# A change to a kernel

A Trainium2 kernel in raw Bass. Each change is traced through the code before it is run; then its result is given, and at the end why.

## The inputs

From the reference program:

~~~python
kernel_name = 'mk_decoder_postln_d4_seqx_r4_945b3a'
~~~

The reference program's inputs, by name, type and shape:

~~~text
x: float32 [16, 128, 256]
ctx_1024: float32 [16, 128, 256]
L0_attn_qkv_w: float32 [256, 768]
L0_attn_qkv_b: float32 [768]
L0_attn_out_w: float32 [256, 256]
L0_attn_out_b: float32 [256]
L0_attn_proj: float32 [16, 16, 64]
L0_xattn_Wq: float32 [256, 256]
L0_xattn_Wk: float32 [256, 256]
L0_xattn_Wv: float32 [256, 256]
L0_ffn_ln1_w: float32 [256]
L0_ffn_ln1_b: float32 [256]
L0_ffn_in_proj_w: float32 [768, 256]
L0_ffn_in_proj_b: float32 [768]
L0_ffn_out_proj_w: float32 [256, 256]
L0_ffn_out_proj_b: float32 [256]
L0_ffn_ln2_w: float32 [256]
L0_ffn_ln2_b: float32 [256]
L0_ffn_router_w: float32 [8, 256]
L0_ffn_w1: float32 [8, 256, 512]
L0_ffn_w2: float32 [8, 512, 256]
L1_attn_norm_w: float32 [256]
L1_attn_Wq: float32 [256, 256]
L1_attn_Wk: float32 [256, 128]
L1_attn_Wv: float32 [256, 128]
L1_attn_Wo: float32 [256, 256]
L1_attn_gate: float32 []
L1_attn_log_temperature: float32 []
L1_xattn_w: float32 [1, 1, 256]
L1_xattn_u: float32 [1, 1, 256]
L1_ffn_wr: float32 [256]
L1_ffn_br: float32 []
L1_ffn_W1: float32 [8, 256, 1024]
L1_ffn_b1: float32 [8, 1024]
L1_ffn_W2: float32 [8, 1024, 256]
L1_ffn_b2: float32 [8, 256]
L2_attn_qkv_w: float32 [256, 768]
L2_attn_c1: float32 []
L2_attn_c2: float32 []
L2_attn_conv1_w: float32 [4, 1, 3]
L2_attn_gn_g: float32 [4]
L2_attn_gn_b: float32 [4]
L2_attn_conv2_w: float32 [1, 4, 3]
L2_attn_conv2_b: float32 [1]
L2_attn_ch_w1: float32 [256, 64]
L2_attn_ch_b1: float32 [64]
L2_attn_ch_w2: float32 [64, 256]
L2_attn_ch_b2: float32 [256]
L2_attn_proj_w: float32 [256, 256]
L2_attn_proj_b: float32 [256]
L2_xattn_Wq: float32 [256, 256]
L2_xattn_bq: float32 [256]
L2_xattn_Wk: float32 [256, 256]
L2_xattn_bk: float32 [256]
L2_xattn_Wv: float32 [256, 256]
L2_xattn_bv: float32 [256]
L2_xattn_Wo: float32 [256, 256]
L2_xattn_bo: float32 [256]
L2_ffn_router_w: float32 [8, 256]
L2_ffn_router_bias: float32 [8]
L2_ffn_sw1: float32 [256, 512]
L2_ffn_sw3: float32 [256, 512]
L2_ffn_sw2: float32 [512, 256]
L2_ffn_ew1: float32 [8, 256, 256]
L2_ffn_ew2: float32 [8, 256, 256]
L3_attn_in_proj_w: float32 [1024, 256]
L3_attn_conv_w: float32 [512, 1, 4]
L3_attn_conv_b: float32 [512]
L3_attn_x_proj_w: float32 [544, 512]
L3_attn_dt_proj_w: float32 [512, 512]
L3_attn_dt_proj_b: float32 [512]
L3_attn_A_log: float32 [512, 16]
L3_attn_D: float32 [512]
L3_attn_out_proj_w: float32 [256, 512]
L3_ffn_k0: bool [512, 1024]
L3_ffn_k1: bool [1024, 1024]
L3_ffn_k2: bool [1024, 256]
L3_ffn_s0: float32 []
L3_ffn_s1: float32 []
L3_ffn_s2: float32 []
~~~

## The kernel

This version passes the check below. Parts that the changes do not touch are left out, as marked.

~~~python
from contextlib import ExitStack
import concourse.bass as bass
from concourse import mybir
F32 = mybir.dt.float32
BF16 = mybir.dt.bfloat16
I32 = mybir.dt.int32
U8 = mybir.dt.uint8
ALU = mybir.AluOpType
ACT = mybir.ActivationFunctionType
AX_X = mybir.AxisListType.X
P = 128
NB = 4
D = 256
# ... lines 14 to 21 left out
EXPERTS = 8
SEQUENCES = 16
GROUPS = 4
ROWS = SEQUENCES * P
# ... lines 26 to 28 left out
SPARE_ROWS = tile_count(2) * TILE
PAIR_DONE = [2, 2, 4, 4]
class Chain:
    def __init__(self, eng, sem):
        self.eng, self.sem, self.n = eng, sem, 0
    def step(self, ins):
        self.n += 1
        ins.then_inc(self.sem, 1)
    def settle(self):
        self.eng.wait_ge(self.sem, self.n)
# ... lines 39 to 41 left out
class Net:
    def __init__(self, nc, cx, params, cols, consts):
        self.nc, self.cx, self.params, self.cols = nc, cx, params, cols
        def sb(name, shape, dt=F32):
            return cx.enter_context(nc.sbuf_tensor(name, shape, dt))
        self.x_all = sb("x_tokens", [P, SEQUENCES, D])
        self.xT_all = sb("x_features", [P, GROUPS, FT, T])
        self.ctx_room = [sb(f"ctx_tokens{i}", [P, NB, D]) for i in range(2)]
        self.r = sb("residual_sum", [P, NB, D])
        self.stats = sb("ln_stats", [P, NB, 6])
        self.mv = sb("ln_mean_var", [P, NB, 2])
        self.var = sb("ln_var_eps", [P, NB])
        self.rvar = sb("ln_inverse_var", [P, NB])
        self.rstd = sb("ln_rstd", [P, NB])
# ... lines 56 to 58 left out
        self.ident = sb("identity", [P, P])
# ... lines 60 to 65 left out
        self.before = sb("earlier_expert", [P, EXPERTS * EXPERTS])
# ... lines 67 to 69 left out
        self.tile_no = sb("tile_numbers", [P, tile_count(2)])
        self.later_block = sb("not_first_block", [P, EXPERTS * SEQUENCES])
# ... lines 72 to 79 stand in the diff
        self.xT = self.xT_all[:, g, :, :]
        self.ctxT = self.ctxT_all[:, g, :, :]
        self.ctx = self.ctx_room[g % 2]
        self.group = g
    def scratch(self, sub):
# ... lines 85 to 91 stand in the diff
        self.nc.all_engine_barrier(sems_to_clear=range(min(nums), max(nums) + 1))
    def weights(self, sub):
        self.stage = sub
        room, at = PLACES[sub]
# ... lines 96 to 104 left out
def transposes(pe, net, src, banks, done, src_ready=None, before=0):
# ... lines 106 to 112 left out
def project(pe, out, w, src, m, start=True, stop=True):
    k = w.shape[1]
    for f in range(k):
        mm = pe.matmul(out, w[:, f, m * P:(m + 1) * P], src[:, f, :], start=start and f == 0,
                       stop=stop and f == k - 1)
# ... lines 118 to 121 left out
        mm = pe.matmul(out, srcT[:, f, seq(b)], w[:, f, :], start=start and f == 0,
                       stop=stop and f == k - 1)
# ... lines 124 to 126 left out
class Finish:
    def __init__(self, net, signals, banks=(0, 1)):
        self.net, self.banks = net, banks
        self.var_ready, self.rstd_ready, self.x_ready, self.xT_in_psum = signals
    def run_dve(self, dve, chain, add, g=0):
        net, nc = self.net, self.net.nc
# ... lines 133 to 147 left out
    def run_act(self, act, g=0):
        net, nc = self.net, self.net.nc
# ... lines 150 to 156 left out
    def run_pe(self, pe, g=0):
        net = self.net
        if net.turn_next:
            if g:
                pe.wait_ge(net.xT_taken, 2 * g)
            transposes(pe, net, net.x, self.banks, self.xT_in_psum, self.x_ready, NB * g)
def load_table(net, func):
    net.table_loads += 1
    at = net.table_loads % 8
# ... lines 166 to 176 left out
    for _ in range(3):
        chain(nc.vector.tensor_tensor(room, out, out, ALU.mult))
        chain(nc.vector.scalar_tensor_tensor(out=room, in0=room, scalar=-0.5, in1=of, op0=ALU.mult, op1=ALU.mult))
        chain(nc.vector.scalar_tensor_tensor(out=out, in0=room, scalar=1.5, in1=out, op0=ALU.add, op1=ALU.mult))
class Norms:
    def __init__(self, net, sb, name, rstd_ready):
        self.net, self.rstd_ready = net, rstd_ready
        self.stats, self.mv = sb(name + "_stats", [P, SEQUENCES, 6]), sb(name + "_mean_var", [P, SEQUENCES, 2])
        self.var, self.rstd, self.room = (sb(name + n, [P, SEQUENCES]) for n in ("_var", "_rstd", "_room"))
    def take(self, chain, n, src):
        chain.step(self.net.nc.vector.bn_stats(self.stats[:, n, :], src))
    def root(self, chain, g):
        nc, of = self.net.nc, slice(NB * g, NB * (g + 1))
# ... lines 190 to 196 left out
    def normalise(self, engine, wait, n, out, src, done):
        wait(self.rstd_ready, n // NB + 1)
        engine.tensor_scalar(out, src, self.mv[:, n, 0:1], self.rstd[:, n:n + 1], ALU.subtract,
                             ALU.mult).then_inc(done, 1)
class Heads16:
    SIDE = (5, 6, 7)
    STEPS = SEQUENCES + 5
    def __init__(self, net, sub, signals, masked, scale, first, pieces, by_act, steps=STEPS):
        self.STEPS = steps
        self.net, self.masked, self.scale, self.first, self.pieces = net, masked, scale, first, pieces
# ... lines 207 to 216 left out
        sb = net.scratch(sub)
# ... lines 218 to 230 left out
    def run_pool(self):
        nc, more = self.net.nc, self.values[1]
        nc.gpsimd.memset(more[:, :, :, DH], 1.0).then_inc(self.ones_ready, 1)
        nc.gpsimd.memset(more[:, :, :, DH + 1:SLOT], 0.0).then_inc(self.ones_ready, 1)
# ... lines 235 to 254 left out
        net, done = self.net, 0
# ... lines 256 to 310 left out
    def run_act(self, act, take, rest=None):
# ... lines 312 to 335 left out
    def run_dve(self, dve, chain, take, rest, between=None):
        net, nc = self.net, self.net.nc
# ... lines 338 to 392 left out
        mm = pe.matmul(out[0:EXPERTS, :], router[:, f, :], xT[:, f, :], start=f == 0, stop=f == FT - 1)
# ... lines 394 to 396 left out
        mm = pe.transpose(out[:, b * EXPERTS:(b + 1) * EXPERTS], rows[0:EXPERTS, seq(b)],
                          net.ident[0:EXPERTS, 0:EXPERTS])
# ... lines 399 to 401 left out
    kind, of = (("x", g - 2), ("c", g - 1), ("y", g - 1), ("", -1))[b]
# ... lines 403 to 407 left out
    def __init__(self, net, sb):
        self.net = net
        self.decay, self.bonus = sb("decay", [P, FT]), sb("bonus", [P, FT])
        self.decays = sb("decays", [P, FT, NB * PAD])
        self.ek, self.ekv = sb("exp_k", [P, NB, PAD]), sb("exp_k_v", [P, NB, PAD])
        self.scans = sb("scans", [P, 4, NB, PAD])
        self.out = sb("quotient", [P, T])
# ... lines 415 to 425 left out
    def run_sp(self, sp, n):
        g, f = divmod(n, FT)
        sp.wait_ge(self.out_ready, n - self.units[0] + 1)
        sp.dma_start(self.net.wkv[g][:, f * T:(f + 1) * T], self.out[:]).then_inc(self.net.wkv_stored, 16)
# ... lines 430 to 461 left out
        data = src[:].rearrange("p b t -> p (b t)")
        mult = self.decays[:, n % FT, :]
# ... lines 464 to 473 left out
        nc, f, at = self.net.nc, n % FT, n - self.units[0]
# ... lines 475 to 502 left out
    def __init__(self, net, banks, signals, order, by_act):
        self.net, self.banks, self.by_act = net, banks, by_act
        self.filled, self.taken_act, self.taken_dve = signals
        self.number = {p: n for n, p in enumerate(order)}
        self.act_upto, self.dve_upto = [], []
        for p in order:
            self.act_upto.append((self.act_upto or [0])[-1] + by_act(p))
            self.dve_upto.append((self.dve_upto or [0])[-1] + (not by_act(p)))
# ... lines 511 to 538 left out
        of = (("x", (k - 8) // 2), ("y", (k - 4) // 2)) if k % 2 == 0 else (("v", k // 2 + 1), ("c", (k - 3) // 2))
# ... lines 540 to 544 left out
        sb = net.scratch(sub)
# ... lines 546 to 786 left out
        added, rstd_ready, x_ready, dve_steps = sig[14:18]
# ... lines 788 to 801 left out
                def store(g):
                    sp.wait_ge(x_ready, NB * (g + 1))
                    net.store_group(sp, g)
# ... lines 805 to 826 left out
                def take(src, kind, g, i):
                    if kind == "k":
                        return nc.scalar.activation(heads.kT[g % 2][:, i, :], src, ACT.Relu,
                                                    bias=w["one_rows"][:, 0:1])
                    return nc.scalar.activation(heads.qT[g % 2][:, i, :], src, ACT.Relu)
# ... lines 832 to 838 left out
                def take(src, kind, g, i):
                    return nc.vector.tensor_scalar(heads.v_heads(g, i),
                                                   src.rearrange("p (b h d) -> p b h d", b=2, h=NH),
                                                   0.0, None, ALU.max)
# ... lines 843 to 874 left out
        h_root, h_ready, xb_ready, x1_ready, base_ready, rstd_ready, x_ready, dve_steps = sig[14:22]
# ... lines 876 to 878 left out
        route = net.routing
# ... lines 880 to 887 left out
        sb = net.scratch(sub)
# ... lines 889 to 892 left out
        before, after = Norms(net, sb, "h", h_root), Norms(net, sb, "x", rstd_ready)
# ... lines 894 to 898 left out
            def _(sp):
                prefetch(sp)
# ... lines 901 to 1075 left out
    shape = [P, n, EXPERTS, EXPERTS]
# ... lines 1077 to 1094 left out
class Routing:
    def __init__(self, net, sb, name, top_k):
        self.net, self.top_k, self.cols = net, top_k, EXPERT_COLS[name]
        self.tiles = tile_count(top_k)
# ... lines 1099 to 1102 left out
        self.slot = [sb(f"slot{k}", [P, SEQUENCES]) for k in range(top_k)]
        self.slot_no = [sb(f"slot_number{k}", [P, SEQUENCES], I32) for k in range(top_k)]
        self.weight = [sb(f"slot_gate{k}", [P, SEQUENCES]) for k in range(top_k)]
# ... lines 1106 to 1116 left out
        self.rounds = {}
# ... lines 1118 to 1131 left out
        mm = pe.matmul(bank[:, 0:n], self.net.ones[:], flat(self.sofar[:, of, :]), start=False, stop=True)
# ... lines 1133 to 1135 left out
    def take_dve(self, bank, of):
        nc, m = self.net.nc, of.stop - of.start
        ins = nc.vector.tensor_tensor(self.rank[:, of, :],
                                      bank[:, 0:m * EXPERTS].rearrange("p (b e) -> p b e", b=m),
                                      self.net.slot0[:].unsqueeze(1).broadcast_to([P, m, EXPERTS]), ALU.add)
        if of.stop == SEQUENCES:
            ins = nc.vector.tensor_copy(self.counts[:], bank[:, m * EXPERTS:(m + 1) * EXPERTS])
        return ins
# ... lines 1144 to 1167 left out
    def table_dve(self, chain):
        net, nc = self.net, self.net.nc
# ... lines 1170 to 1177 left out
        shape = [P, self.tiles, EXPERTS]
# ... lines 1179 to 1192 left out
        net, nc = self.net, self.net.nc
# ... lines 1194 to 1201 left out
class Sparse:
    XT, HIDDEN, OUT = (0, 1), (2, 3, 4, 7), (5, 6)
    def __init__(self, net, sub, name, signals, routing, n_hidden, func, rooms, scale=None, bias=False):
        top_k = routing.top_k
        self.net, self.name, self.top_k, self.n, self.func = net, name, top_k, n_hidden, func
        self.rooms, self.x_rooms, self.scale, self.bias = rooms, min(rooms, 4), scale, bias
        self.tiles = tile_count(top_k)
        (self.xT_in_psum, self.xT_ready, self.hidden_in_psum, self.hidden_ready, self.out_in_psum,
         self.out_ready) = signals[4:10]
        self.stored, self.x_loaded, self.w_loaded = signals[10:12], signals[12:16], signals[16:16 + rooms]
        self.scattered, self.gathered = net.scattered, net.gathered
        self.rows_moved = routing.rows_moved
        self.cols = EXPERT_COLS[name]
        self.slot_no, self.weight, self.table = routing.slot_no, routing.weight, routing.table
        sb = net.scratch(sub)
        self.xt = [sb(f"tile_x{i}", [P, 2, D]) for i in range(self.x_rooms)]
        room = sb("tile_weights", [P, max(rooms * self.cols, top_k * SEQUENCES * D)])
        self.w = [room[:, i * self.cols:(i + 1) * self.cols] for i in range(rooms)]
        self.rows = [tiles(room[:, k * SEQUENCES * D:(k + 1) * SEQUENCES * D], SEQUENCES) for k in range(top_k)]
# ... lines 1221 to 1228 left out
        at = 2 * self.n * D + m
        return self.w[t % self.rooms][:, at:at + 1]
    def b2(self, t):
        at = 2 * self.n * D + self.n
# ... lines 1233 to 1239 stand in the diff
            if t >= self.x_rooms:
# ... lines 1241 to 1245 left out
        def load_w(t):
# ... lines 1247 to 1251 left out
            sp.dma_start(self.w[t % self.rooms],
                         net.params[self.name + "_experts"][:, bass.ds(at, self.cols)]).then_inc(
# ... lines 1254 to 1261 left out
        prefetch(sp)
        for t in range(self.tiles):
            if t + early < self.tiles:
                load_x(t + early)
# ... lines 1266 to 1275 stand in the diff
                    self.rows[k][:, b, :], None, net.slots_dram,
                    bass.IndirectOffsetOnAxis(ap=self.slot_no[k][:, b:b + 1], axis=0)).then_inc(
                        self.gathered[b // NB], 16)
    def run_pe(self, pe):
        net, units = self.net, self.n // 2
# ... lines 1281 to 1319 left out
    def run_act(self, act):
        net, units = self.net, self.n // 2
# ... lines 1322 to 1335 left out
    def run_dve(self, dve):
        net, nc = self.net, self.net.nc
# ... lines 1338 to 1350 left out
        for t in range(self.tiles):
# ... lines 1352 to 1354 left out
            if t >= 2:
                dve.wait_ge(self.stored[t % 2], 16 * (t // 2))
            bank = net.banks[self.OUT[t % 2]].rearrange("p (j d) -> p j d", j=2)
            if self.bias:
                ins = nc.vector.tensor_tensor(self.y[t % 2][:], bank,
# ... lines 1360 to 1363 left out
    def add(self, dve, chain, g, base):
        net, nc = self.net, self.net.nc
        dve.wait_ge(self.gathered[g], 16 * NB * (self.rows_moved + self.top_k))
        def of(b):
            n = g * NB + b
            if self.top_k == 1:
                return nc.vector.tensor_tensor(net.r[:, b, :], base[:, n, :], self.rows[0][:, n, :], ALU.add)
            chain(nc.vector.scalar_tensor_tensor(
                out=net.r[:, b, :], in0=self.rows[0][:, n, :], scalar=self.weight[0][:, n:n + 1],
                in1=base[:, n, :], op0=ALU.mult, op1=ALU.add))
            return nc.vector.scalar_tensor_tensor(
# ... lines 1375 to 1435 stand in the diff
        for kind in members:
            for n in range(kind.start, kind.stop):
                chain.step(nc.vector.bn_aggr(self.mv[:, r, n, :], self.stats[:, r, n, :]))
        chain.settle()
        for kind in members:
# ... lines 1441 to 1444 left out
            else:
                chain(ts(self.var[:, r, kind], var[:, kind], EPS, None, ALU.add))
        of = slice(members[0].start, members[-1].stop)
        inverse_root_dve(self.net, chain, self.rstd[:, r, of], self.var[:, r, of], self.room[:, r, of])
        chain(nc.vector.scalar_tensor_tensor(out=self.shift[:, r, of], in0=mean[:, of], scalar=-1.0,
# ... lines 1450 to 1460 stand in the diff
    wq, wkv, wo = (tiles(w[n], FT) for n in ("wq", "wkv", "wo"))
    with ExitStack() as sub:
        sb = net.scratch(sub)
        temp = sb("temperature", [P, 1])
        squares = sb("squares", [P, NB, 6, HD])
        length, inverse, room = (sb(n, [P, NB, 6]) for n in ("square_sum", "inverse_length", "root_room"))
# ... lines 1467 to 1476 left out
        (hT_in_psum, hT_ready, qkv_in_psum, squares_ready, reduced, v_ready, ones_ready, unit_ready, unitT_in_psum,
         unitT_ready, scores_ready, max_ready, neg_ready, negT_in_psum, negT_ready, shifted_ready, exp_ready,
# ... lines 1479 to 1484 stand in the diff
        route.begin(route_signals)
        keys, octave, fl, above = (sb(n, [P, SEQUENCES]) for n in ("keys", "octave", "floor", "above"))
        whole = sb("whole", [P, SEQUENCES], I32)
        ROUNDS, COUNT = (slice(0, 4), slice(4, 8), slice(8, 16)), 7
        turns = Turns(net, sb, rstd_ready)
# ... lines 1490 to 1492 left out
        def x_of(g):
            return net.x_all[:, NB * g:NB * (g + 1), :]
        with nc.Block() as block:
            @block.sync
            def _(sp):
                prefetch(sp)
                for g in range(GROUPS):
                    sp.wait_ge(qkv_in_psum, NB * (g + 1))
                    sp.wait_ge(net.wkv_stored, 16 * GROUPS * FT)
                    sp.dma_start(net.xT_all[:, g, :, :].rearrange("p f t -> p (f t)"),
                                 net.wkv[g]).then_inc(wkv_loaded[g], 16)
            @block.tensor
# ... lines 1505 to 1511 stand in the diff
                        pe.wait_ge(cT_ready, 2 * (g - 1))
                    for f in range(FT):
                        for b in range(NB):
                            mm = pe.transpose(net.banks[HT[f]][:, seq(b)], x_of(g)[:, b, f * P:(f + 1) * P],
# ... lines 1516 to 1535 left out
                def four(u, lhs_tile, rhs_tile, mask, done, shift):
# ... lines 1537 to 1547 left out
                    for a in range(4):
                        b, i = 2 * u + a // 2, a % 2
                        for j in range(2):
                            rows = slice(HD * j, HD * (j + 1))
# ... lines 1552 to 1634 left out
            def _(act):
# ... lines 1636 to 1674 left out
                def normalise(g, i, kind, done):
                    turns.wait(act, i)
                    for b in range(NB):
                        nc.scalar.activation(x_of(g)[:, b, :], x_of(g)[:, b, :], ACT.Identity,
                                             scale=turns.scale(i, kind, b),
                                             bias=turns.bias(i, kind, b)).then_inc(done, 1)
                def sigmoid(g):
                    act.wait_ge(x1_ready, NB * (g + 1))
# ... lines 1683 to 1693 stand in the diff
                        take_x(g + 1)
                        take_qkv(g + 1)
# ... lines 1696 to 1701 left out
                    if g:
# ... lines 1703 to 1708 stand in the diff
                normalise(GROUPS - 1, GROUPS + 1, turns.LN2, x2_ready)
            @block.vector
# ... lines 1711 to 1718 stand in the diff
                    for b in range(NB):
                        dve.wait_ge(squares_ready, NB * g + b + 1)
                        nc.vector.reduce_sum(length[:, b, :], squares[:, b, :, :], AX_X).then_inc(reduced, 1)
                    dve.wait_ge(reduced, NB * (g + 1))
                    flat = lambda ap: ap[:].rearrange("p b h -> p (b h)")
                    chain(ts(flat(length), flat(length), 1e-24, None, ALU.max))
                    inverse_root_dve(net, chain, flat(inverse), flat(length), flat(room))
                    rms = turns.rstd[:, g, turns.RMS]
                    chain(tt(inverse[:], inverse[:], rms.unsqueeze(2).broadcast_to([P, NB, 6]), ALU.mult))
                    if g:
                        dve.wait_ge(unitT_in_psum, 3 * g)
                    for b in range(NB):
                        dve.wait_ge(v_ready, NB * g + b + 1)
                        tt(qk[:, b, :, :], net.banks[QKV[b]][:, 0:6 * HD].rearrange("p (h d) -> p h d", h=6),
                           inverse[:, b, :].unsqueeze(2).broadcast_to([P, 6, HD]),
                           ALU.mult).then_inc(unit_ready, 1)
                def maxima(g):
                    if g:
                        dve.wait_ge(negT_in_psum, g)
                    for u in range(2):
                        for j in range(2):
                            dve.wait_ge(scores_ready, 4 * g + 2 * u + j + 1)
                            nc.vector.reduce_max(mx[:, 2 * u:2 * u + 2, :, j],
                                                 net.banks[SCORES[u][j]][:].rearrange(
                                                     "p (b i k) -> p b i k", b=2, i=2),
                                                 AX_X).then_inc(max_ready, 1)
# ... lines 1745 to 1783 left out
                def choose(i):
# ... lines 1785 to 1795 left out
                    route.sofar_dve(chain, of)
                def place(i):
                    dve.wait_ge(counted, i + 1)
                    route.take_dve(net.banks[COUNT], ROUNDS[i]).then_inc(counts_taken, 1)
# ... lines 1800 to 1810 stand in the diff
                        second(g - 2)
                    if g:
                        residual(g - 1)
# ... lines 1814 to 1819 stand in the diff
                    if g == GROUPS - 1:
                        dve.wait_ge(net.ready["l1_ffn"], 16)
# ... lines 1822 to 1836 left out
                place(2)
# ... lines 1838 to 1843 stand in the diff
                    pool.wait_ge(x2_ready, of.stop)
                    route.scatter_pool(pool, net.x_all, of)
    net.end_sublayer()
def l1_ffn(net, prefetch):
    nc = net.nc
    with ExitStack() as sub:
        dve_steps = net.signals(40)[39]
        finish = Finish(net, net.signals(40)[32:36])
        experts = Sparse(net, sub, "l1_ffn", net.signals(24), net.routing, 8, ACT.Relu, rooms=3, bias=True)
        with nc.Block() as block:
            @block.sync
            def _(sp):
                experts.run_sp(sp, prefetch)
            @block.tensor
            def _(pe):
                experts.run_pe(pe)
                for g in range(GROUPS):
                    net.use(g)
                    finish.run_pe(pe, g)
            @block.scalar
            def _(act):
                experts.run_act(act)
                for g in range(GROUPS):
                    net.use(g)
                    finish.run_act(act, g)
            @block.vector
            def _(dve):
                chain = Chain(dve, dve_steps)
                experts.run_dve(dve)
                for g in range(GROUPS):
                    net.use(g)
                    finish.run_dve(dve, chain, experts.add(dve, chain, g, net.x_all), g)
            @block.gpsimd
            def _(pool):
                experts.run_pool(pool)
    net.end_sublayer()
CONV = 4
CT_ = CONV * NB
def l2_attn(net, prefetch):
# ... lines 1883 to 1886 left out
    ROWS = slice(0, CT_)
    with ExitStack() as sub:
        sb = net.scratch(sub)
# ... lines 1890 to 1893 left out
        base = sb("attn_base", [P, CONV, NB])
        rows_in = sb("rows", [CT_, P + 2])
# ... lines 1896 to 1911 left out
        finish = Finish(net, net.signals(4))
        QK, V, SMALL, CHANNEL, Y = (2, 3, 4, 5), (6, 7), 0, 1, (2, 3, 4, 5)
        small, channel = net.banks[SMALL], net.banks[CHANNEL]
        with nc.Block() as block:
            @block.sync
            def _(sp):
                prefetch(sp)
# ... lines 1919 to 1978 left out
            def _(dve):
                chain = Chain(dve, dve_steps)
                tt, ts, stt = nc.vector.tensor_tensor, nc.vector.tensor_scalar, nc.vector.scalar_tensor_tensor
# ... lines 1982 to 2058 left out
                def add(b):
                    dve.wait_ge(y_ready, b + 1)
                    return stt(out=net.r[:, b, :], in0=net.banks[Y[b]][:, 0:D], scalar=weights[:, b:b + 1],
                               in1=xb[:, b, :], op0=ALU.mult, op1=ALU.add)
                finish.run_dve(dve, chain, add)
            @block.gpsimd
            def _(pool):
                nc.gpsimd.memset(rows_in[:], 0.0)
                nc.gpsimd.memset(act_in[:], 0.0).then_inc(zeros_ready, 1)
                pool.wait_ge(net.ready["l2_attn"], 16)
                nc.gpsimd.tensor_tensor(xb[:], net.x[:], w["bo"].unsqueeze(1).broadcast_to([P, NB, D]),
                                        ALU.add).then_inc(xb_ready, 1)
# ... lines 2071 to 2077 left out
        xb_ready, rstd_ready, x_ready, dve_steps = sig[14:]
# ... lines 2079 to 2083 left out
        x_all, last = net.x_all, NB * (GROUPS - 1)
        with nc.Block() as block:
            @block.sync
            def _(sp):
                prefetch(sp)
# ... lines 2089 to 2172 left out
        sb = net.scratch(sub)
# ... lines 2174 to 2176 left out
        finish = Finish(net, net.signals(29)[25:])
        route = Routing(net, sb, "l2_ffn", 2)
        route.begin(net.signals(24)[22:])
        experts = Sparse(net, sub, "l2_ffn", net.signals(20), route, 2, ACT.Gelu, rooms=4)
# ... lines 2181 to 2186 left out
        base = tiles(net.xT_all[:].rearrange("p g f t -> p (g f t)"), SEQUENCES)
# ... lines 2188 to 2194 left out
            def _(sp):
                sp.wait_ge(table_ready, 1)
                experts.run_sp(sp, prefetch)
# ... lines 2198 to 2310 left out
            def _(pool):
                route.scatter_pool(pool, net.x_all, every)
                experts.run_pool(pool)
# ... lines 2314 to 2338 left out
        self.net, (self.in_psum, self.steps) = net, signals
        room, at = PLACES["l3_attn"]
# ... lines 2341 to 2347 left out
    def run_pe(self, pe):
        pe.wait_ge(self.net.ready["l3_attn"], 16)
        for i in range(DT_):
            for k in range(DT_):
                mm = pe.matmul(self.net.banks[self.BANKS[i]][:], self.rank[:, k, i * P:(i + 1) * P],
                               self.dt[:, k, :], start=k == 0, stop=k == DT_ - 1)
            mm.then_inc(self.in_psum, 1)
    def run_act(self, act):
        net = self.net
# ... lines 2357 to 2371 left out
        sb = net.scratch(sub)
        u = [sb(f"conv_silu{i}", [P, DT_, T]) for i in range(3)]
        zs = sb("silu_z", [P, DT_, T])
        dt = sb("step", [P, DT_, T])
# ... lines 2376 to 2399 left out
        def x_of(g):
            return net.x_all[:, g * NB:(g + 1) * NB, :]
# ... lines 2402 to 2405 left out
        def normalise(engine, wait, g, b):
            wait(rstd_ready, g + 1)
            engine.tensor_scalar(x_of(g)[:, b, :], net.r[:, b, :], net.mv[:, b, 0:1], net.rstd[:, b:b + 1],
                                 ALU.subtract, ALU.mult).then_inc(x_ready, 1)
# ... lines 2410 to 2714 left out
                def step(g, m):
                    pool.wait_ge(log_ready, g + 1)
                    pool.wait_ge(positive_ready, DT_ * g + m + 1)
                    if g:
                        pool.wait_ge(decay_ready, 2 * ((g - 1) * UNITS + STATES * (m // 2 + 1)))
                    tt(dt[:, m, :], ex[:, m, :], positive[:, m, :], ALU.add).then_inc(dt_ready, 1)
# ... lines 2721 to 2793 left out
    net.stage = "l3_xattn"
    with ExitStack() as sub:
        kv = net.scratch(sub)("kv", [P, NB, FT, D])
        kv_in_psum, kv_ready, y_ready, dve_steps = net.signals(8)[4:]
# ... lines 2798 to 2800 left out
            def _(sp):
                prefetch(sp)
# ... lines 2803 to 2815 left out
            def _(act):
                for b in range(NB):
                    act.wait_ge(kv_in_psum, b + 1)
                    nc.scalar.activation(kv[:, b, :, :].rearrange("p f d -> p (f d)"), net.banks[2 + b][:],
                                         ACT.Copy, scale=1.0 / P).then_inc(kv_ready, 1)
                finish.run_act(act)
            @block.vector
            def _(dve):
                chain = Chain(dve, dve_steps)
                def add(b):
                    dve.wait_ge(y_ready, PAIR_DONE[b])
                    return nc.vector.tensor_tensor(net.r[:, b, :], net.x[:, b, :], half(net, (6, 7), b),
                                                   ALU.add)
                finish.run_dve(dve, chain, add)
# ... lines 2830 to 2832 left out
    def __init__(self, room):
        self.high, self.middle, self.low = room
        self.each = room
def l3_ffn(net, prefetch):
    nc = net.nc
    w = net.weights("l3_ffn")
    with ExitStack() as sub:
# ... lines 2840 to 2863 left out
        with nc.Block() as block:
            @block.sync
            def _(sp):
                prefetch(sp)
                for g in range(GROUPS):
                    sp.wait_ge(finish.x_ready, NB * (g + 1))
                    net.store_out(sp, g)
# ... lines 2871 to 2949 left out
            def _(dve):
# ... lines 2951 to 2976 left out
                def output(g):
                    net.use(g)
                    def add(b):
                        dve.wait_ge(y_ready, NB * g + PAIR_DONE[b])
                        ins = nc.vector.scalar_tensor_tensor(
                            out=net.r[:, b, :], in0=half(net, Y, b), scalar=w["s2"], in1=net.x[:, b, :],
                            op0=ALU.mult, op1=ALU.add)
                        return ins
# ... lines 2985 to 3027 left out
SUBLAYERS = ["l0_attn", "l0_xattn", "l0_ffn_attention", "l0_ffn_experts", "l1_attn", "l1_ffn",
             "l2_attn", "l2_xattn", "l2_ffn", "l3_attn", "l3_xattn", "l3_ffn"]
PLACES = {"l0_attn": (0, 0), "l0_xattn": (1, 0), "l0_ffn_attention": (0, 0), "l0_ffn_experts": (1, 0),
# ... lines 3031 to 3036 left out
def decoder(nc, x, ctx, out, params, cols, consts):
    with ExitStack() as cx:
# ... lines 3039 to 3046 left out
        net.ready = {s: cx.enter_context(nc.semaphore(f"{s}_weights_ready")) for s in SUBLAYERS}
        net.ctx_ready = [cx.enter_context(nc.semaphore(f"ctx{i}_ready")) for i in range(2)]
        net.scattered = cx.enter_context(nc.semaphore("rows_scattered"))
        net.gathered = [cx.enter_context(nc.semaphore(f"rows_gathered{g}")) for g in range(GROUPS)]
# ... lines 3051 to 3054 left out
        net.x_back = [[cx.enter_context(nc.semaphore(f"x_back{i}_group{g}")) for g in range(GROUPS)]
                      for i in range(2)]
        out_stored = cx.enter_context(nc.semaphore("out_stored"))
        between = [nc.dram_tensor(f"stream{i}", x.shape, F32).ap() for i in range(2)]
        net.wkv = nc.dram_tensor("context_quotients", [GROUPS, P, FT * T], F32).ap()
        net.c_rows = nc.dram_tensor("state_outputs", [GROUPS, STATES, T], F32).ap()
        net.slots_dram = nc.dram_tensor("expert_slots", [EXPERTS * ROWS + SPARE_ROWS, D], F32).ap()
        ctx_g = ctx.rearrange("(g b) t d -> g t b d", b=NB)
        x_g = x.rearrange("(g b) t d -> g t b d", b=NB)
        def load_weights(sp, sub):
            n = sum(c for _, c in cols.get(sub, []))
            if n:
                room, at = PLACES[sub]
                sp.dma_start(net.w_room[room][:, at:at + n], params[sub]).then_inc(net.ready[sub], 16)
        def zero_slots(sp, k):
            r = ROWS if k < EXPERTS else SPARE_ROWS
            sp.wait_ge(zeros_ready, 1)
            sp.dma_start(net.slots_dram[k * ROWS:k * ROWS + r, :].rearrange("(j p) d -> p j d", p=P),
                         net.zeros[:].unsqueeze(1).broadcast_to([P, r // P, D])).then_inc(net.slots_zeroed, 16)
# ... lines 3074 to 3077 left out
        def store_group(sp, g):
            sp.dma_start(group_rows(between[0], g), net.x_all[:, g * NB:(g + 1) * NB, :]).then_inc(x_stored[0], 16)
        def load_across(sp):
            sp.wait_ge(x_stored[0], 16 * GROUPS)
            for n in range(SEQUENCES):
                sp.dma_start(net.x_all[:, n, :], across_rows(between[0], n)).then_inc(net.x_back[0][n // NB], 16)
        def store_across(sp, g):
            for n in range(g * NB, (g + 1) * NB):
                sp.dma_start(across_rows(between[1], n), net.x_all[:, n, :]).then_inc(x_stored[1], 16)
        def load_groups(sp):
            sp.wait_ge(x_stored[1], 16 * SEQUENCES)
            for g in range(GROUPS):
                sp.dma_start(net.x_all[:, g * NB:(g + 1) * NB, :], group_rows(between[1], g)).then_inc(
                    net.x_back[1][g], 16)
        def store_out(sp, g):
# ... lines 3093 to 3098 stand in the diff
                def _(sp):
                    for g in range(GROUPS):
                        sp.dma_start(net.x_all[:, g * NB:(g + 1) * NB, :], x_g[g]).then_inc(io_done, 16)
# ... lines 3102 to 3111 left out
                    for g in range(GROUPS):
                        if g >= 2:
                            sp.wait_ge(ctxT_in_psum, 2 * g - 2)
                        sp.dma_start(net.ctx_room[g % 2][:], ctx_g[g]).then_inc(net.ctx_ready[g % 2], 16)
                @block.gpsimd
                def _(pool):
                    nc.gpsimd.memset(net.zeros[:], 0.0).then_inc(zeros_ready, 1)
                    for buf in net.negmax:
                        nc.gpsimd.memset(buf[:], 0.0)
                    nc.gpsimd.memset(net.v1[:], 0.0)
                    nc.gpsimd.drain()
                    nc.gpsimd.memset(net.v1[:, :, :, DH], 1.0)
# ... lines 3124 to 3154 left out
        def run(names):
            for name in names:
                i = SUBLAYERS.index(name)
                net.turn_next = i + 1 < len(SUBLAYERS) and SUBLAYERS[i + 1] in WANTS_XT
                following = SUBLAYERS[i + 1] if i + 1 < len(SUBLAYERS) else None
                def prefetch(sp):
# ... lines 3161 to 3168 stand in the diff
                        for k in range(GROUPS, EXPERTS + 1):
                            zero_slots(sp, k)
                    if name == "l3_xattn" and g + 1 < GROUPS:
                        sp.dma_start(net.ctx_room[(g + 1) % 2][:], ctx_g[g + 1]).then_inc(
                            net.ctx_ready[(g + 1) % 2], 16)
                    elif following == "l3_xattn" and g == 0:
                        sp.dma_start(net.ctx_room[0][:], ctx_g[0]).then_inc(net.ctx_ready[0], 16)
# ... lines 3176 to 3182 left out
        def routing(scope, name, top_k):
            net.routing = Routing(net, lambda n, shape, dt=F32: scope.enter_context(
                nc.sbuf_tensor(f"{name}_route_{n}", shape, dt)), name, top_k)
        with ExitStack() as early:
            room = lambda name, shape, dt=F32: early.enter_context(nc.sbuf_tensor(name, shape, dt))
# ... lines 3188 to 3207 left out
            def _(sp):
                sp.wait_ge(out_stored, 16 * GROUPS)
def rows(a):
    import numpy as np
    k, n = a.shape
    return np.ascontiguousarray(a.reshape(k // P, P, n).transpose(1, 0, 2)).reshape(P, -1)
def spread(v):
# ... lines 3215 to 3341 left out
~~~

## The check

Each version is built for the chip and then run in the instruction-level simulator with its race detector on. The run must end, and the outputs must be finite and agree with the reference within bounds. A version can fail by a data race, a semaphore race, a deadlock, NaN or inf, wrong values, a read of memory that it has not written, or a refusal by the build. The simulator fills memory that was never written with NaN and refuses most reads of bytes that still belong to an earlier tile.

## Change 1, to the kernel above

~~~diff
--- before.py
+++ after.py
@@ -72,8 +72,8 @@
         self.w_room = [sb(f"weights{i}", [P, n]) for i, n in enumerate(cols["room"])]
         self.psum = cx.enter_context(nc.psum_tensor("bank", [P, 8, 512], F32))
         self.banks = [self.psum[:, i, :] for i in range(8)]
-        self.pool = [cx.enter_context(nc.semaphore(f"signal{i}")) for i in range(41)]
-        self.xT_taken = self.pool[40]
+        self.pool = [cx.enter_context(nc.semaphore(f"signal{i}")) for i in range(47)]
+        self.xT_taken = self.pool[46]
         self.consts = consts
     def use(self, g):
         self.x = self.x_all[:, g * NB:(g + 1) * NB, :]
@@ -85,7 +85,7 @@
         return lambda name, shape, dt=F32: sub.enter_context(
             self.nc.sbuf_tensor(f"{self.stage}{self.group}_{name}", shape, dt))
     def signals(self, n):
-        assert n <= 40
+        assert n <= 46
         return self.pool[:n]
     def end_sublayer(self):
         nums = [s.num for s in self.pool]
@@ -1233,7 +1233,7 @@
         return self.w[t % self.rooms][:, at:at + D]
     def tile_rows(self, row):
         return self.net.slots_dram[bass.ds(row, TILE), :].rearrange("(j p) d -> p j d", p=P)
-    def run_sp(self, sp, prefetch):
+    def run_sp(self, sp, prefetch, at_tile={}):
         net = self.net
         row = {}
         def load_x(t):
@@ -1266,10 +1266,14 @@
                 load_w(t + early)
             sp.wait_ge(self.out_ready, t + 1)
             sp.dma_start(self.tile_rows(row[t]), self.y[t % 2][:]).then_inc(self.stored[t % 2], 16)
+            if t in at_tile:
+                at_tile[t](sp)
+    def wait_stored(self, engine):
+        for i in range(2):
+            engine.wait_ge(self.stored[i], 16 * ((self.tiles + 1 - i) // 2))
     def run_pool(self, pool):
         net, nc = self.net, self.net.nc
-        for i in range(2):
-            pool.wait_ge(self.stored[i], 16 * ((self.tiles + 1 - i) // 2))
+        self.wait_stored(pool)
         for b in range(SEQUENCES):
             for k in range(self.top_k):
                 nc.gpsimd.indirect_dma_start(
@@ -1375,61 +1379,117 @@
                 out=net.r[:, b, :], in0=self.rows[1][:, n, :], scalar=self.weight[1][:, n:n + 1],
                 in1=net.r[:, b, :], op0=ALU.mult, op1=ALU.add)
         return of
+class Arrival:
+    def __init__(self, net, slot_no, weight, moved, rows):
+        self.net, self.slot_no, self.weight, self.moved, self.rows = net, slot_no, weight, moved, rows
+    def run_pool(self):
+        net, nc = self.net, self.net.nc
+        for n in range(SEQUENCES):
+            for k, slot_no in enumerate(self.slot_no):
+                nc.gpsimd.indirect_dma_start(
+                    self.rows(k, n), None, net.slots_dram,
+                    bass.IndirectOffsetOnAxis(ap=slot_no[:, n:n + 1], axis=0)).then_inc(net.gathered[n // NB], 16)
+    def sum_dve(self, dve, chain, out, base, n, take):
+        stt = self.net.nc.vector.scalar_tensor_tensor
+        if n % NB == 0:
+            dve.wait_ge(self.net.gathered[n // NB], 16 * NB * (self.moved + len(self.slot_no)))
+        for k, weight in enumerate(self.weight):
+            chain(stt(out=out, in0=self.rows(k, n), scalar=weight[:, n:n + 1], in1=out if k else base, op0=ALU.mult,
+                      op1=ALU.add))
+        take(out)
+PLACES_IN_BLOCK = P // SEQUENCES
+class Homes:
+    def __init__(self, net):
+        self.net = net
+        room = net.ctx_room[1][:].rearrange("p b d -> p (b d)")
+        self.slot_no = [room[:, k * SEQUENCES:(k + 1) * SEQUENCES].bitcast(I32) for k in range(2)]
+        self.weight = [room[:, k * SEQUENCES:(k + 1) * SEQUENCES] for k in range(2, 4)]
+        at = 4 * SEQUENCES
+        self.pick_seq = room[:, at:at + SEQUENCES]
+        self.keep_place = room[:, at + SEQUENCES:at + SEQUENCES + PLACES_IN_BLOCK]
+        self.spread = [room[:, P * (k + 1):P * (k + 2)] for k in range(4)]
+        self.numbers = room[:, 5 * P:5 * P + 2 * SEQUENCES]
+    def spread_dve(self, chain, sources, ready):
+        nc, by_place = self.net.nc, self.net.ident[:].rearrange("q (p s) -> q p s", s=SEQUENCES)
+        chain.step(nc.vector.reduce_sum(self.pick_seq, by_place.rearrange("q p s -> q s p"), AX_X))
+        chain(nc.vector.reduce_sum(self.keep_place, by_place, AX_X))
+        shape = [P, SEQUENCES, PLACES_IN_BLOCK]
+        for k, src in enumerate(sources):
+            nc.vector.tensor_tensor(self.spread[k].rearrange("q (n p) -> q n p", n=SEQUENCES),
+                                    src.unsqueeze(2).broadcast_to(shape),
+                                    self.keep_place.unsqueeze(1).broadcast_to(shape), ALU.mult).then_inc(ready, 1)
+    def bring_pe(self, pe, bank, ready, done):
+        pe.wait_ge(ready, 4)
+        for k in range(4):
+            mm = pe.matmul(bank[:, k * SEQUENCES:(k + 1) * SEQUENCES], self.spread[k], self.pick_seq, start=True,
+                           stop=True)
+        mm.then_inc(done, 1)
+    def take_dve(self, dve, chain, bank, done):
+        nc = self.net.nc
+        dve.wait_ge(done, 1)
+        chain(nc.vector.tensor_scalar(self.numbers, bank[:, 0:2 * SEQUENCES], 0.25, None, ALU.add))
+        for k in range(2):
+            chain.step(nc.vector.tensor_copy(self.slot_no[k], self.numbers[:, k * SEQUENCES:(k + 1) * SEQUENCES]))
+            chain.step(nc.vector.tensor_copy(self.weight[k],
+                                             bank[:, (k + 2) * SEQUENCES:(k + 3) * SEQUENCES]))
+        chain.settle()
 def l0_ffn_experts(net, prefetch):
     nc = net.nc
     w = net.weights("l0_ffn_experts")
     with ExitStack() as sub:
-        dve_steps = net.signals(40)[39]
-        finish = Finish(net, net.signals(40)[32:36])
+        dve_steps, spread_ready, brought = net.signals(40)[37:]
         experts = Sparse(net, sub, "l0_ffn_experts", net.signals(25), net.routing, 4, ACT.Gelu, rooms=4,
                          scale=(w["ln2_w"], w["ln2_b"]))
+        homes, route = Homes(net), net.routing
+        BROUGHT = net.banks[experts.OUT[0]]
+        def store(sp):
+            for g in range(GROUPS):
+                net.store_across(sp, g)
         with nc.Block() as block:
             @block.sync
             def _(sp):
-                experts.run_sp(sp, prefetch)
-                for g in range(GROUPS):
-                    sp.wait_ge(finish.x_ready, NB * (g + 1))
-                    net.store_across(sp, g)
+                experts.run_sp(sp, prefetch, {0: store, 4: net.load_groups})
+                experts.wait_stored(sp)
             @block.tensor
             def _(pe):
+                homes.bring_pe(pe, BROUGHT, spread_ready, brought)
+                pe.wait_ge(dve_steps, 8)
                 experts.run_pe(pe)
-                for g in range(GROUPS):
-                    net.use(g)
-                    finish.run_pe(pe, g)
             @block.scalar
             def _(act):
                 load_table(net, ACT.Gelu)
                 experts.run_act(act)
-                for g in range(GROUPS):
-                    net.use(g)
-                    finish.run_act(act, g)
             @block.vector
             def _(dve):
                 chain = Chain(dve, dve_steps)
+                homes.spread_dve(chain, [a[:] for a in route.slot + route.weight], spread_ready)
+                homes.take_dve(dve, chain, BROUGHT, brought)
+                nc.vector.engine_nop().then_inc(dve_steps, 1)
                 experts.run_dve(dve)
-                for g in range(GROUPS):
-                    net.use(g)
-                    finish.run_dve(dve, chain, experts.add(dve, chain, g, net.x_all), g)
-            @block.gpsimd
-            def _(pool):
-                experts.run_pool(pool)
+    net.homes = homes
     net.end_sublayer()
 Q_HEADS, KV_HEADS, HD = 4, 2, 64
 class Turns:
-    LN2, LN1, RMS = slice(0, 4), slice(4, 8), slice(8, 12)
+    LN2, LN1, RMS, NEW = slice(0, 4), slice(4, 8), slice(8, 12), slice(12, 16)
+    ORDER = [-4, -2, -3, -1] + list(range(GROUPS + 2))
     def __init__(self, net, sb, rstd_ready):
         self.net, self.rstd_ready = net, rstd_ready
-        rounds = GROUPS + 4
-        self.stats = sb("turn_stats", [P, rounds, 3 * NB, 6])
-        self.mv = sb("turn_mean_var", [P, rounds, 3 * NB, 2])
-        self.var, self.rstd, self.room, self.shift = (sb("turn_" + n, [P, rounds, 3 * NB])
+        rounds = len(self.ORDER)
+        self.stats = sb("turn_stats", [P, rounds, 4 * NB, 6])
+        self.mv = sb("turn_mean_var", [P, rounds, 4 * NB, 2])
+        self.var, self.rstd, self.room, self.shift = (sb("turn_" + n, [P, rounds, 4 * NB])
                                                       for n in ("var", "rstd", "room", "shift"))
+    def round_of_new(self, g):
+        return (-4, -3)[g] if g < 2 else g - 3
     def members(self, i):
-        return [kind for kind, g in ((self.LN2, i - 2), (self.LN1, i - 1), (self.RMS, i + 2)) if 0 <= g < GROUPS]
+        if i < -2:
+            return [self.NEW]
+        of = ((self.LN2, i - 2), (self.LN1, i - 1), (self.RMS, i + 2), (self.NEW, i + 3 if i >= -1 else -1))
+        return [kind for kind, g in of if 0 <= g < GROUPS]
     def take(self, chain, i, kind, b, src):
-        chain.step(self.net.nc.vector.bn_stats(self.stats[:, i + 2, kind.start + b, :], src))
+        chain.step(self.net.nc.vector.bn_stats(self.stats[:, self.ORDER.index(i), kind.start + b, :], src))
     def roots(self, chain, i):
-        nc, r, members = self.net.nc, i + 2, self.members(i)
+        nc, r, members = self.net.nc, self.ORDER.index(i), self.members(i)
         tt, ts = nc.vector.tensor_tensor, nc.vector.tensor_scalar
         mean, var = self.mv[:, r, :, 0], self.mv[:, r, :, 1]
         chain.settle()
@@ -1450,11 +1510,11 @@
                                              in1=self.rstd[:, r, of], op0=ALU.mult, op1=ALU.mult))
         nc.vector.engine_nop().then_inc(self.rstd_ready, 1)
     def wait(self, engine, i):
-        engine.wait_ge(self.rstd_ready, i + 3)
+        engine.wait_ge(self.rstd_ready, self.ORDER.index(i) + 1)
     def scale(self, i, kind, b):
-        return self.rstd[:, i + 2, kind.start + b:kind.start + b + 1]
+        return self.rstd[:, self.ORDER.index(i), kind.start + b:kind.start + b + 1]
     def bias(self, i, kind, b):
-        return self.shift[:, i + 2, kind.start + b:kind.start + b + 1]
+        return self.shift[:, self.ORDER.index(i), kind.start + b:kind.start + b + 1]
 def l1_attn(net, prefetch):
     nc = net.nc
     w = net.weights("l1_attn")
@@ -1479,6 +1539,9 @@
          sums_ready, context_ready, cT_in_psum, cT_ready, y_ready, r_ready, rstd_ready, x1_ready, gate_ready,
          wkv_in_psum, gated, added, x2_ready, temp_ready, dve_steps, *wkv_loaded) = net.signals(36)
         counted, counts_taken, *route_signals = net.signals(40)[36:]
+        arrived = net.signals(41)[40]
+        rows = [sb(f"rows{k}", [P, SEQUENCES, D]) for k in range(2)]
+        arrival = Arrival(net, net.homes.slot_no, net.homes.weight, 0, lambda k, n: rows[k][:, n, :])
         choice = net.weights("l1_ffn")
         net.weights("l1_attn")
         route = net.routing
@@ -1505,7 +1568,7 @@
             def _(pe):
                 pe.wait_ge(net.ready["l1_attn"], 16)
                 def turn_x(g):
-                    pe.wait_ge(net.x_back[1][g], 16)
+                    pe.wait_ge(arrived, NB * (g + 1))
                     if g == 1:
                         pe.wait_ge(v_ready, NB)
                     if g >= 2:
@@ -1683,11 +1746,16 @@
                     if g:
                         act.wait_ge(added, g)
                     nc.scalar.activation(gate[:], x_of(g), ACT.Sigmoid).then_inc(gate_ready, 1)
+                def arrive(g):
+                    normalise(g, turns.round_of_new(g), turns.NEW, arrived)
                 act.wait_ge(net.ready["l1_attn"], 16)
                 nc.scalar.activation(temp[:], w["log_temperature"], ACT.Exp).then_inc(temp_ready, 1)
+                arrive(0)
                 take_x(0)
+                arrive(1)
                 take_qkv(0)
                 take_unit(0)
+                arrive(2)
                 act.wait_ge(temp_ready, 1)
                 for g in range(GROUPS):
                     if g + 1 < GROUPS:
@@ -1703,6 +1771,8 @@
                         sigmoid(g - 1)
                     if g >= 2:
                         normalise(g - 2, g, turns.LN2, x2_ready)
+                    if g == 0:
+                        arrive(3)
                 normalise(GROUPS - 1, GROUPS, turns.LN1, x1_ready)
                 sigmoid(GROUPS - 1)
                 normalise(GROUPS - 2, GROUPS, turns.LN2, x2_ready)
@@ -1711,8 +1781,14 @@
             def _(dve):
                 chain = Chain(dve, dve_steps)
                 tt, ts, stt = nc.vector.tensor_tensor, nc.vector.tensor_scalar, nc.vector.scalar_tensor_tensor
+                def arrive(g):
+                    dve.wait_ge(net.x_back[1][g], 16)
+                    for b in range(NB):
+                        x = x_of(g)[:, b, :]
+                        arrival.sum_dve(dve, chain, x, x, NB * g + b, lambda x: turns.take(
+                            chain, turns.round_of_new(g), turns.NEW, b, x))
                 def mean_squares(g):
-                    dve.wait_ge(net.x_back[1][g], 16)
+                    dve.wait_ge(arrived, NB * (g + 1))
                     for b in range(NB):
                         turns.take(chain, g - 2, turns.RMS, b, x_of(g)[:, b, :])
                 def unit_length(g):
@@ -1800,11 +1876,16 @@
                     dve.wait_ge(counts_taken, i + 1)
                     route.slots_dve(chain, ROUNDS[i])
                 route.clear_dve(chain)
-                for g in range(2):
-                    mean_squares(g)
-                    turns.roots(chain, g - 2)
-                    if g == 0:
-                        unit_length(0)
+                arrive(0)
+                turns.roots(chain, -4)
+                mean_squares(0)
+                turns.roots(chain, -2)
+                arrive(1)
+                turns.roots(chain, -3)
+                unit_length(0)
+                arrive(2)
+                mean_squares(1)
+                turns.roots(chain, -1)
                 for g in range(GROUPS):
                     maxima(g)
                     if g >= 2:
@@ -1814,6 +1895,8 @@
                     take_max(g)
                     if g + 1 < GROUPS:
                         unit_length(g + 1)
+                    if g + 3 < GROUPS:
+                        arrive(g + 3)
                     if g + 2 < GROUPS:
                         mean_squares(g + 2)
                     turns.roots(chain, g)
@@ -1838,6 +1921,7 @@
                 route.table_dve(chain)
             @block.gpsimd
             def _(pool):
+                arrival.run_pool()
                 for values in v:
                     nc.gpsimd.memset(values[:, :, :, HD], 1.0).then_inc(ones_ready, 1)
                 for of in ROUNDS:
@@ -3093,6 +3177,7 @@
             sp.dma_start(group_rows(out, g), net.x_all[:, g * NB:(g + 1) * NB, :]).then_inc(out_stored, 16)
         net.zero_slots = zero_slots
         net.store_group, net.store_across, net.store_out = store_group, store_across, store_out
+        net.load_groups = load_groups
         def start():
             with nc.Block() as block:
                 @block.sync
@@ -3161,8 +3246,6 @@
                     g = net.group
                     if name == "l0_ffn_attention":
                         load_across(sp)
-                    if name == "l1_attn":
-                        load_groups(sp)
                     if following and g == 0:
                         load_weights(sp, following)
                     if i == 1:
~~~

### Trace

1. The diff in order.
- Net: `self.pool` grows from 41 to 47 semaphores, `xT_taken` becomes pool[46], and the bound in `signals` becomes 46.
- Sparse: `run_sp` gains `at_tile`, and `wait_stored` is split out.
- New `Arrival`: gathers slots into `rows` and sums them on the Vector engine.
- New `Homes`: uses ctx_room[1], and transposes slot and weight tables through bank 5.
- l0_ffn_experts: drops Finish and the Pool block. It stores and reloads x_all inside `run_sp`. Semaphores 37, 38 and 39 become dve_steps, spread_ready and brought.
- Turns: adds kind NEW (12:16) and an ORDER of 10 rounds. The stored round index changes from i+2 to ORDER.index(i).
- l1_attn: adds `arrived` = pool[40], two 16 KiB `rows` buffers and new `arrive` steps on ACT, DVE and Pool. Waits on x_back become waits on arrived.
- decoder: `load_groups` is exported and leaves the l1_attn prefetch.

2. Do the Homes regions overlap? The room is 4*256 = 1024 floats. slot_no takes 0:32, weight 32:64, pick_seq 64:80, keep_place 80:88, spread 128:640 and numbers 640:672. They are disjoint.

3. Is the Homes mapping right? With q = 16p+s, keep_place[q,p'] is 1 where p'=p, and pick_seq[q,s'] is 1 where s'=s. The matmul gives out[8n+p, s] = src[16p+s, n], which fits `PLACES_IN_BLOCK` = 8. The body of `across_rows` is left out, so the layout itself rests on that. Adding 0.25 keeps the integer under truncation or nearest rounding.

4. Bank 5. Four matmuls with `start=True` write disjoint 16-column ranges. The Trainium skill's PSUM page says that `first_mm` clears bits and not data, and none of these groups accumulates later, so earlier columns survive. PE waits for spread_ready 4, and pick_seq was settled before the first spread.
DVE waits for brought 1. Its steps are 1 and 2 (the reductions), 3 (numbers) and 4 to 7 (the copies). After the settle, the engine_nop makes 8. `pe.wait_ge(dve_steps, 8)` therefore keeps the experts' matmuls off bank 5 until it has been read. The local chain is not used again in that block.

5. x_all in l0_ffn_experts. At tile 0, SP issues 16 stores to between[1]. At tile 4, `sp.wait_ge(x_stored[1], 16 * SEQUENCES)` waits for 256, so every store has finished reading x_all before the reload writes it. SP does not wait on the reload's own semaphore before the barrier. Its semaphore x_back[1][g] is outside the pool, and DVE `arrive` waits for 16 on it. That hazard closes.

6. Gathers. `experts.wait_stored(sp)` waits for every tile store before the barrier, so l1_attn's Pool gathers read landed rows. Each gathered[g] gets 4*2*16 = 128, and the wait is 16*4*(0+2) = 128.
Could the l1 scatter overwrite slots that are still to be gathered? The scatter waits for x2_ready 4. ACT issues that normalise at g=2, after `arrive(3)` at g=0, which needs DVE to have passed gathered[3]. All gathers are complete by then.

7. Turns order. DVE runs roots -4, -2, -3, -1 and then 0 upward, the same as ORDER. Members:
- -4: NEW(0)
- -2: RMS(0)
- -3: NEW(1)
- -1: RMS(1) and NEW(2)
- 0: RMS(2) and NEW(3)
- 1: LN1(0) and RMS(3)
The member slices are contiguous each time. `wait` asks for index+1, which matches one nop per root call.

8. Deadlock at the start? ACT arrive(0) needs roots(-4), which DVE issues first. DVE mean_squares(0) needs arrived 4. ACT arrive(1) follows take_x(0), which needs only PE turn_x(0) with arrived 4. unit_length(0) needs squares from take_qkv(0), which ACT reaches after roots(-3).
mean_squares(1) needs arrived 8, already given. ACT arrive(2) needs roots(-1), which does not need it. At g=0, DVE needs arrived 12, given before ACT's loop. arrive(3) on ACT needs roots(0), which needs take_qkv(1), earlier in the same ACT trip. At g=1, mean_squares(3) needs arrived 16. No cycle appears in the printed lines.

9. Does every reader of the Turns tables use the new index? `scale` and `bias` do. The unchanged `unit_length` does not:
`rms = turns.rstd[:, g, turns.RMS]`.
Under the old index, RMS of group g was taken in round g-2 and stored at g. It is now stored at ORDER.index(g-2):
- g=0: written at 1, read at 0.
- g=1: written at 3, read at 1.
- g=2: written at 4, read at 2.
- g=3: written at 5, read at 3.

10. What lies at the locations read? Index 0 is round -4, whose members are `[self.NEW]`, so `of = slice(12, 16)`. `inverse_root_dve(self.net, chain, self.rstd[:, r, of], ...)` writes only rstd[:, 0, 12:16]. Columns 8:12 at index 0 have no writer. Index 2 is round -3, also NEW alone, so its 8:12 has no writer either. Index 1 holds group 0's RMS and index 3 holds group 1's, so groups 1 and 3 would take another group's factor.
Could an omitted clear fill the tensor? The printed constructor only allocates it, and the DVE sequence ahead of unit_length(0) shows only `route.clear_dve`, which belongs to routing. No printed line fills it.

11. How does it show? The first `unit_length(0)` executes `chain(tt(inverse[:], inverse[:], rms.unsqueeze(2)..., ALU.mult))`, reading four unwritten floats per partition. If those bytes were never touched by any sublayer, they are NaN. If an earlier sublayer's scratch lay there, they are that tensor's leftovers. Either way it is a read of memory this tensor never wrote, and it happens on every schedule. The placement of turn_rstd cannot be formed from the printed lines, so whether the bytes are NaN or an earlier tensor's leftovers stays open.

12. Remaining places. The two rows buffers add 32 KiB and the Turns tables grow by a few KiB. The total cannot be formed because the other scratch is partly left out. `arrived` = pool[40] does not meet the unpacked signals(36) or [36:40]. WAR on x_of(g): ACT normalises in place after the bn_stats reads were settled in `roots`. This closes.

13. Weighing. The handover through Homes, the reload and the arrival waits all close. The stale index in unit_length is certain, and it is met in group 0 before any output exists. The forecast is failure by reading rstd[:, 0, 8:12], which nothing has written. Wrong scales in groups 1 and 3 would follow if the run went on.

Verdict before the run: it reads memory that it has not written, or goes out of bounds (chance of passing: 4 in 100).

### Result

The version read memory that it had not written, or went out of bounds.

~~~text
RuntimeError: Attempt to read data for sbuf tensor l1_attn0_turn_rstd (id: 184) accessed memory that's potentially conflicting with
  - l0_ffn_attention0_chosen (line 85, 
~~~

## Trying a fix

Steps 9 to 11 found this. The refused `l1_attn0_turn_rstd` read is likely `rms` in `unit_length`; the bytes still belong to `l0_ffn_attention0_chosen`, and the message is cut after line 85. The reader must use `ORDER.index(g - 2)`, where `roots` stores RMS.

~~~diff
--- before.py
+++ after.py
@@ -1800,5 +1800,5 @@
                     chain(ts(flat(length), flat(length), 1e-24, None, ALU.max))
                     inverse_root_dve(net, chain, flat(inverse), flat(length), flat(room))
-                    rms = turns.rstd[:, g, turns.RMS]
+                    rms = turns.rstd[:, turns.ORDER.index(g - 2), turns.RMS]
                     chain(tt(inverse[:], inverse[:], rms.unsqueeze(2).broadcast_to([P, NB, 6]), ALU.mult))
                     if g:
~~~

Groups 0 to 3 now read indices 1, 3, 4 and 5, each written by a `roots` call that precedes its `unit_length` on the Vector engine. The patch adds no wait and no memory. What remains is a second fault behind the first: a left-out reader with the old index, or a race among the arrivals, the reload and the scatter. The printed orders close, so a pass is expected. Chance of passing: 87 in 100.

The patched version passed the check.

The pass confirms that `turns.ORDER.index(g - 2)` cures the fault: `unit_length` now reads the entries that `roots` wrote for its group. It adds no order and gives up no overlap and no part of the change. The arrival waits, the reload and the scatter that the forecast named raised nothing in the check; that is support in the simulator, not proof for lines left out, and the patched version was not run on a chip.

## Why change 1 failed

The rule that decides is the checker's: it refuses most reads of bytes that still belong to an earlier tile, this read on the Vector engine among them. Before the change, storage at `i + 2` put round g-2 at index g, so the direct subscript was right. A chip would be harmed, by the code's own arithmetic: groups 0 and 2 would scale by leftover bytes, groups 1 and 3 by another group's factors (not run).

The trace in hindsight. The forecast was right. Steps 9 and 10 decided it: the stale index, and no writer for the columns read. The message settles the doubt left open in step 11, NaN or leftovers, as far as the simulator goes: the bytes still belonged to an earlier sublayer's tensor.

Step 8's "needs arrived 8, already given" holds if, as that step says, the squares come from `take_qkv(0)`: ACT gives counts 5 to 8 in `arrive(1)`, before `take_qkv(0)`, and DVE waits for those squares in `unit_length(0)`, ahead of `mean_squares(1)`. Step 8's ACT order inside `take_x` and `take_qkv`, and the row layout in step 3, rested on left-out bodies. The patched version keeps both parts, and its pass supports them in the simulator.

To carry over. When a change renumbers the slots of a table behind accessor methods, look for every direct subscript of that table outside them, and for each index it yields, list which columns the new order really writes and whose values they hold.
